# A change to a kernel

A Trainium2 kernel in raw Bass. Each change is traced through the code before it is run; then its result is given, and at the end why.

## The inputs

From the reference program:

~~~python
kernel_name = 'mk_flamingo_gated_d2_seqx_r4_6d6212'
~~~

The reference program's inputs, by name, type and shape:

~~~text
x: float32 [32, 100, 256]
ctx_1024: float32 [32, 361, 256]
g_xattn: float32 [2]
g_ffn: float32 [2]
L0_xattn_Wq: float32 [256, 256]
L0_xattn_bq: float32 [256]
L0_xattn_Wk: float32 [256, 256]
L0_xattn_bk: float32 [256]
L0_xattn_Wv: float32 [256, 256]
L0_xattn_bv: float32 [256]
L0_xattn_Wo: float32 [256, 256]
L0_xattn_bo: float32 [256]
L0_ffn_gru_w_ih: float32 [3072, 256]
L0_ffn_gru_w_hh: float32 [3072, 1024]
L0_ffn_expr_w: float32 [1024, 256]
L0_ffn_ctx_w: float32 [1024, 256]
L0_ffn_ctx_b: float32 [1024]
L0_ffn_gate_w: float32 [8, 512, 256]
L0_ffn_up_w: float32 [8, 512, 256]
L0_ffn_down_w: float32 [8, 256, 512]
L0_ffn_shared_gate_w: float32 [512, 256]
L0_ffn_shared_up_w: float32 [512, 256]
L0_ffn_shared_down_w: float32 [256, 512]
L1_ffn_router_w: float32 [256, 8]
L1_ffn_w1: float32 [8, 256, 1024]
L1_ffn_b1: float32 [8, 1024]
L1_ffn_w2: float32 [8, 1024, 256]
L1_ffn_b2: float32 [8, 256]
~~~

## The kernel

This version passes the check below. Parts that the changes do not touch are left out, as marked.

~~~python
from contextlib import ExitStack
from dataclasses import dataclass
import concourse.bass as bass
from concourse import mybir
F32 = mybir.dt.float32
F16 = mybir.dt.float16
I32 = mybir.dt.int32
U32 = mybir.dt.uint32
ALU = mybir.AluOpType
ACT = mybir.ActivationFunctionType
AX = mybir.AxisListType
P = 128
B, S, DIM = 32, 100, 256
KV, KC = 361, 121
KVP = 3 * KC
KLAST = KV - 2 * KC
KT = DIM // P
HEADS, HD = 16, 16
HG = HEADS // 4
LN_EPS = 1e-5
class Chain:
    def __init__(self, engine, semaphore, start=0):
        self.engine, self.semaphore, self.value = engine, semaphore, start
    def step(self, instruction):
        self.value = self.value + 1
        instruction.then_inc(self.semaphore, 1)
        self.engine.wait_ge(self.semaphore, self.value)
    def together(self, *instructions):
        for instruction in instructions:
            instruction.then_inc(self.semaphore, 1)
        self.value = self.value + len(instructions)
        self.engine.wait_ge(self.semaphore, self.value)
def repeat(engine, count, turn_of):
    turn_of(0)
    with engine.Fori(1, count) as i:
        turn_of(i)
# ... lines 37 to 43 stand in the diff
        stats = ctx.enter_context(nc.sbuf_tensor(f"stats_{stage}", [S, GROUP, 6], F32))
        mean_var = ctx.enter_context(nc.sbuf_tensor(f"mean_var_{stage}", [S, GROUP, 2], F32))
        stats_done = ctx.enter_context(nc.semaphore(f"stats_done_{stage}"))
# ... lines 47 to 52 stand in the diff
            def _(sp):
                for g in range(B // GROUP):
                    some = slice(g * GROUP, (g + 1) * GROUP)
# ... lines 56 to 61 stand in the diff
                on_gpsimd(pool)
        @block.vector
        def _(dve):
            for g in range(B // GROUP):
                if source is not None:
                    dve.wait_ge(rows_in[g], 16)
                for u in range(GROUP):
                    nc.vector.bn_stats(stats[:, u, :], rows[:, GROUP * g + u, :]).then_inc(stats_done, 1)
                dve.wait_ge(taken, 2 * g)
                for u in range(GROUP):
                    dve.wait_ge(stats_done, GROUP * g + u + 1)
                    nc.vector.bn_aggr(mean_var[:, u, :], stats[:, u, :]).then_inc(aggregated, 1)
                dve.wait_ge(aggregated, GROUP * g + GROUP)
                group = slice(GROUP * g, GROUP * g + GROUP)
                nc.vector.tensor_copy(mean[:, group], mean_var[:, :, 0]).then_inc(taken, 1)
                nc.vector.tensor_scalar(rstd[:, group], mean_var[:, :, 1], LN_EPS, None, ALU.add).then_inc(taken, 1)
            dve.wait_ge(taken, 2 * (B // GROUP) - 1)
            dve.wait_ge(root_ready, 1)
            nc.vector.reciprocal(rstd, rstd).then_inc(aggregated, 1)
            dve.wait_ge(aggregated, B + 1)
        @block.scalar
        def _(act):
            act.wait_ge(taken, 2 * (B // GROUP))
            nc.scalar.activation(rstd, rstd, ACT.Sqrt).then_inc(root_ready, 1)
def normalize(nc, out, rows, mean, rstd, b):
    return nc.vector.tensor_scalar(out, rows, mean[:, bass.ds(b, 1)], rstd[:, bass.ds(b, 1)], ALU.subtract, ALU.mult)
def normalized_rows_out(nc, rows, mean, rstd, h_rows, hT, ident):
    AT_ONCE = 4
    with ExitStack() as ctx:
        h = [ctx.enter_context(nc.sbuf_tensor(f"h{u}", [S, DIM], F32)) for u in range(AT_ONCE)]
        turned = [ctx.enter_context(nc.psum_tensor(f"turned{u}", [P, 512], F32)) for u in range(AT_ONCE)]
# ... lines 93 to 96 left out
        block = ctx.enter_context(nc.Block())
        @block.vector
        def _(dve):
            def turn_of(i):
                for u in range(AT_ONCE):
                    b = AT_ONCE * i + u
                    dve.wait_ge(h_stored[u], 16 * i)
                    reused(dve, h_turned, i, u, AT_ONCE)
                    normalize(nc, h[u][:], rows[:, bass.ds(b, 1), :].rearrange("p a n -> p (a n)"), mean, rstd, b).then_inc(h_ready, 1)
            repeat(dve, B // AT_ONCE, turn_of)
        @block.tensor
        def _(pe):
            def turn_of(i):
                for u in range(AT_ONCE):
                    b = AT_ONCE * i + u
                    pe.wait_ge(h_ready, b + 1)
                    reused(pe, hT_ready, i, u, AT_ONCE)
                    for k in range(KT):
                        last = nc.tensor.transpose(turned[u][:, k * S:(k + 1) * S], h[u][:, k * P:(k + 1) * P], ident[0:S, 0:S])
                    last.then_inc(h_turned, 1)
            repeat(pe, B // AT_ONCE, turn_of)
        @block.scalar
        def _(act):
            def turn_of(i):
                for u in range(AT_ONCE):
                    b = AT_ONCE * i + u
                    act.wait_ge(h_turned, b + 1)
                    nc.scalar.copy(hT[:, :, :, bass.ds(b, 1)].rearrange("p k s a -> p k (s a)"),
                                   turned[u][:, 0:KT * S].rearrange("p (k s) -> p k s", k=KT)).then_inc(hT_ready, 1)
            repeat(act, B // AT_ONCE, turn_of)
            act.wait_ge(hT_ready, B)
        @block.sync
        def _(sp):
            def turn_of(i):
                for u in range(AT_ONCE):
                    b = AT_ONCE * i + u
                    sp.wait_ge(h_ready, b + 1)
                    sp.dma_start(h_rows[bass.ds(b, 1)].rearrange("a s d -> (a s) d"), h[u][:]).then_inc(h_stored[u], 16)
            repeat(sp, B // AT_ONCE, turn_of)
            for u in range(AT_ONCE):
                sp.wait_ge(h_stored[u], 16 * (B // AT_ONCE))
def constants(nc, pool, filled, ident, one_row):
    nc.gpsimd.memset(ident[:, :], 0.0).then_inc(filled, 1)
    nc.gpsimd.memset(one_row[:, :], 1.0).then_inc(filled, 1)
    pool.wait_ge(filled, 2)
# ... lines 142 to 147 stand in the diff
        turn_of(2 * i - 1, 1, False, False)
        turn_of(2 * i, 0, False, False)
    turn_of(count - 1, (count - 1) % 2, False, True)
def at_least(engine, semaphore, value):
    if not isinstance(value, int) or value > 0:
        engine.wait_ge(semaphore, value)
def attention_weights(nc, ctx, wqT, wkT, bqk, wvT, bv, woT, bo, head_mask, g_xattn):
    def sb(name, shape):
        return ctx.enter_context(nc.sbuf_tensor("att_" + name, shape, F32))
    tiles = [sb(name, [P, KT, DIM]) for name in ("wq", "wk", "wv", "wo")]
    tiles += [sb("bq_bk", [P, 2, KT]), sb("head_mask", [P, 2]), sb("bv_all", [P, DIM]), sb("bo_gated", [P, DIM]),
              sb("gate", [P, 2])]
    sources = [wqT, wkT, wvT, woT, bqk, head_mask] + [row.partition_broadcast(P) for row in (bv, bo, g_xattn)]
    return tiles, sources
def attention(nc, rows, mean, rstd, ctxT, weights, weights_in, x1, ident,
              whh, whhT, whh_in, to_clear, cleared_rows):
    with ExitStack() as ctx:
        def sb(name, shape, dt=F32):
            return ctx.enter_context(nc.sbuf_tensor("att_" + name, shape, dt))
        def ps(name):
            return ctx.enter_context(nc.psum_tensor("att_" + name, [P, 512], F32))
        def sem(name):
            return ctx.enter_context(nc.semaphore("att_" + name))
# ... lines 171 to 211 left out
        block = ctx.enter_context(nc.Block())
# ... lines 213 to 219 left out
        def _(sp):
            def turn_of(i):
                for u in range(2):
                    b = 2 * i + u
                    if not isinstance(i, int):
                        sp.wait_ge(v_ready, 3 * (b - 1))
                    sp.dma_start(c_in[u][:], ctxT[bass.ds(b, 1)].rearrange("a p k n -> (a p) k n")).then_inc(ctx_arrived[u], 16)
            repeat(sp, B // 2, turn_of)
# ... lines 228 to 312 left out
        def _(dve):
            def normalized(b):
                at_least(dve, xnT_psum, b)
                normalize(nc, xn[:], rows_of(b), mean, rstd, b).then_inc(xn_ready, 1)
# ... lines 317 to 376 left out
        def _(pe):
            def turn_x(b):
                pe.wait_ge(xn_ready, b + 1)
                for k in range(KT):
                    done = nc.tensor.transpose(misc[:, k * S:(k + 1) * S], xn[:, k * P:(k + 1) * P], ident[0:S, 0:S])
# ... lines 382 to 408 left out
            def turn_probs(b, h):
                pe.wait_ge(p_ready, HEADS * b + h + 1)
                at_least(pe, odd_ready if h % 2 else even_ready, HEADS // 2 * b + h // 2)
                for m in range(3):
                    done = nc.tensor.transpose(turned[h % 2][0:KC, m * S:(m + 1) * S], probs[h % KEPT][:, m * KC:(m + 1) * KC], ident[0:S, 0:S])
# ... lines 414 to 426 left out
            def turn_back(b):
                pe.wait_ge(att_ready, b + 1)
                for c in range(HG):
                    done = nc.tensor.transpose(misc[0:S, c * P:(c + 1) * P], att[:, c, :], ident[:, :])
                done.then_inc(back_psum, 1)
            def turn_attn(b):
                pe.wait_ge(attn_ready, b + 1)
                for k in range(KT):
                    done = nc.tensor.transpose(misc[:, 256 + k * S:256 + (k + 1) * S],
                                               attn[:].rearrange("p h d -> p (h d)")[:, k * P:(k + 1) * P], ident[0:S, 0:S])
# ... lines 437 to 542 left out
        rows = a.shape[1]
# ... lines 544 to 549 left out
    at, rows = place_of(n)
# ... lines 551 to 553 left out
def gru(nc, whh, whh_in, wihT, hT, wcT, ctx_b, weT, states, stat, ident, last, room, shared_w, shared_sources):
    with ExitStack() as ctx:
        def sb(name, shape, dt=F32):
            return ctx.enter_context(nc.sbuf_tensor("gru_" + name, shape, dt))
        def ps(name):
            return ctx.enter_context(nc.psum_tensor("gru_" + name, [P, 512], F32))
        def sem(name):
            return ctx.enter_context(nc.semaphore("gru_" + name))
# ... lines 562 to 575 left out
        ps_e = [ps("ps_e0"), ps("ps_e1")]
# ... lines 577 to 585 left out
        with ExitStack() as first:
# ... lines 587 to 590 left out
            def _(sp):
                sp.dma_start(wc, wcT).then_inc(small_in, 16)
                for q in range(4):
                    sp.dma_start(cb[32 * q:32 * q + 32, :], ctx_b[q * GQ:(q + 1) * GQ].partition_broadcast(32)).then_inc(small_in, 16)
                sp.dma_start(wih[:], wihT).then_inc(inputs_in, 16)
                sp.dma_start(we[:], weT).then_inc(inputs_in, 16)
                sp.wait_ge(small_in, 5 * 16)
                sp.wait_ge(inputs_in, 2 * 16)
                for tile, source in shared_sources:
                    sp.dma_start(tile, source).then_inc(last.shared_in, 16)
            @block.vector
            def _(dve):
                nc.vector.tensor_reduce(x_mean[:], hT[:].rearrange("p k s b -> p k b s"), AX.X, ALU.add).then_inc(dve_own, 1)
                dve.wait_ge(dve_own, 1)
                nc.vector.tensor_scalar(x_mean[:], x_mean[:], 1.0 / S, None, ALU.mult).then_inc(mean_ready, 1)
                dve.wait_ge(small_in, 5 * 16)
                dve.wait_ge(h0_psum, 1)
                nc.vector.tensor_tensor(h[0][:], ps_n[:, 0:GQ], cb, ALU.add).then_inc(h_ready, 1)
                dve.wait_ge(h_ready, 1)
            @block.tensor
            def _(pe):
                pe.wait_ge(small_in, 5 * 16)
                pe.wait_ge(mean_ready, 1)
                for q in range(4):
                    for k in range(KT):
                        last = nc.tensor.matmul(ps_n[32 * q:32 * q + 32, 0:GQ], x_mean[:, k, :], wc[:, k, q * GQ:(q + 1) * GQ],
                                                start=(k == 0), stop=(k == KT - 1))
                last.then_inc(h0_psum, 1)
        block = ctx.enter_context(nc.Block())
# ... lines 620 to 626 left out
        def _(sp):
            def turn_of(it):
                for j in range(STEPS):
                    u = (j + 1) % 2
                    sp.wait_ge(h_ready, STEPS * it + j + 2)
                    sp.dma_start(states[bass.ds(it, 1), j].rearrange("a b (q n) -> (a q) b n", q=4), h[u][:]).then_inc(stored[u], 16)
                for u in range(2):
                    sp.wait_ge(stored[u], 16 * 2 * it + 32)
                sp.wait_ge(prod_ready, 4 * it)
                sp.dma_start(routed.rearrange("p e d -> p (e d)"),
                             states[bass.ds(it, 1)].rearrange("a j b n -> (a j b) n")).then_inc(routed_in, 16)
            repeat(sp, TILES, turn_of)
        @block.gpsimd
        def _(pool):
            def take_inputs(it, u):
                nc.gpsimd.tensor_copy(xt[u], hT[:, :, bass.ds(STEPS * it, STEPS), :]).then_inc(xt_ready, 1)
            def steps(it, u):
                for j in range(STEPS):
                    pool.wait_ge(stateT_ready[0], STEPS * it + j + 1)
                    if j == 0 and u is not None:
# ... lines 647 to 686 left out
        def _(act):
            def turn_of(it):
                for j in range(STEPS):
# ... lines 690 to 692 left out
                    if j >= 2:
                        act.wait_ge(e_done, STEPS * it + 2 * (j - 1))
                        at_least(act, prod_ready, 4 * (it - 1) + 1)
                        nc.scalar.copy(expr.rearrange("p e d -> p (e d)")[:, (j - 2) * 512:(j - 1) * 512], ps_e[j - 2][:, :]).then_inc(e_copied, 1)
# ... lines 697 to 703 left out
        def _(pe):
            pe.wait_ge(whh_in, 16 * GC)
            def steps(it, u):
                pe.wait_ge(xt_ready, it + 1)
                for j in range(STEPS):
# ... lines 709 to 720 left out
                    for half in range(2):
                        nc.tensor.transpose(ps_t[half][:, 0:P], h[j % 2][:, half * P:(half + 1) * P], ident[:, :]).then_inc(turned, 1)
                    if j % 2 == 0:
                        pe.wait_ge(e_copied, 2 * it)
                    for k in range(KT):
                        last = nc.tensor.matmul(ps_e[j // 2][:, (j % 2) * GQ:(j % 2 + 1) * GQ], xt[u][:, k, :, :].rearrange("p j b -> p (j b)"),
# ... lines 727 to 753 left out
def mixture_stage(nc, last, stat, weight, slot, tile_expert, iota_e, below, ones, ident, g_ffn, gate, hT, shared_w, experts_w,
            guT, dnT, h_rows, h_all, spare, moe_in, moe_out):
    with ExitStack() as ctx:
        def sb(name, shape, dt=F32):
            return ctx.enter_context(nc.sbuf_tensor("mix_" + name, shape, dt))
        def ps(name):
            return ctx.enter_context(nc.psum_tensor("mix_" + name, [P, 512], F32))
        def sem(name):
            return ctx.enter_context(nc.semaphore("mix_" + name))
# ... lines 763 to 806 left out
        ps_r, ps_x, ps_m, ps_y = ps("ps_r"), ps("ps_x"), ps("ps_m"), ps("ps_y")
# ... lines 808 to 810 left out
        ps_t = [ps_y, ps_m]
# ... lines 812 to 814 left out
        own, filled = sem("own"), sem("filled")
# ... lines 816 to 827 left out
        block = ctx.enter_context(nc.Block())
# ... lines 829 to 891 left out
        def _(act):
# ... lines 893 to 935 left out
            def take_y(n, u, first):
# ... lines 937 to 939 left out
                nc.scalar.copy(y[u], ps_y[:, 0:DIM]).then_inc(y_ready, 1)
# ... lines 941 to 967 left out
        def routing_steps(dve):
            v = nc.vector
            chain = Chain(dve, own)
# ... lines 971 to 1162 left out
        def _(pe):
# ... lines 1164 to 1200 left out
            def turn_x(n, u, count):
                pe.wait_ge(xs_in[u], count)
                if not isinstance(n, int) or n > 0:
                    pe.wait_ge(xT_ready, n)
                for k in range(KT):
                    done = nc.tensor.transpose(ps_x[:, k * P:(k + 1) * P], xs[u][:, k * P:(k + 1) * P], ident[:, :])
                done.then_inc(x_turned, 1)
            def up(psum, half, e, u):
                for k in range(KT):
                    done = nc.tensor.matmul(psum[:, :], xT[u][:, k, :],
# ... lines 1211 to 1213 left out
            def turn_mid(n, u):
                pe.wait_ge(mid_ready, n + 1)
                for c in range(FC):
                    done = nc.tensor.transpose(ps_m[:, c * P:(c + 1) * P], mid[u][:, c * P:(c + 1) * P], ident[:, :])
                done.then_inc(m_turned, 1)
            def down(n, e):
                pe.wait_ge(midT_ready, n + 1)
                for c in range(FC):
                    done = nc.tensor.matmul(ps_y[:, 0:DIM], midT[:, c, :],
# ... lines 1223 to 1257 left out
def combine(nc, moe_out, x1, weight, slot, gate, x2):
    with ExitStack() as ctx:
        def sb(name, shape, dt=F32):
            return ctx.enter_context(nc.sbuf_tensor("mix_" + name, shape, dt))
        def sem(name):
            return ctx.enter_context(nc.semaphore("mix_" + name))
# ... lines 1264 to 1270 left out
        own, x2_ready = sem("combine_own"), sem("x2_ready")
        x2_stored = [sem(f"x2_stored{u}") for u in range(2)]
        block = ctx.enter_context(nc.Block())
# ... lines 1274 to 1277 left out
        def _(sp):
            for g in range(GROUPS):
                u = g % 2
                if g >= 2:
                    sp.wait_ge(x2_stored[u], 16 * STEPS * (g // 2))
                sp.dma_start(shared[u][:], shared_rows[g]).then_inc(rows_in[u], 16)
                for j in range(STEPS):
                    sp.dma_start(x[u][32 * j:32 * j + 32], group_of(x1, g, j)).then_inc(rows_in[u], 16)
        @block.gpsimd
        def _(pool):
            for it in range(TILES):
                g, t = divmod(it, N)
                if g >= 2:
                    pool.wait_ge(x2_ready, it - 2 * N + 1)
                for k in range(2):
                    nc.gpsimd.indirect_dma_start(pair[g % 2][k][:, t, :], None, moe_out,
                                                 bass.IndirectOffsetOnAxis(ap=slot[:, it, k:k + 1], axis=0)).then_inc(pair_in[it % (2 * N)], 16)
        @block.vector
        def _(dve):
            chain = Chain(dve, own)
            for it in range(TILES):
                g, t = divmod(it, N)
                u = g % 2
                if t == 0:
                    dve.wait_ge(rows_in[u], 16 * (STEPS + 1) * (g // 2 + 1))
                dve.wait_ge(pair_in[it % (2 * N)], 32 * (it // (2 * N) + 1))
                for k in range(2):
                    chain.step(nc.vector.scalar_tensor_tensor(shared[u][:, t, :], pair[u][k][:, t, :], weight[:, it, k:k + 1],
                                                              shared[u][:, t, :], ALU.mult, ALU.add))
                nc.vector.scalar_tensor_tensor(x[u][:, t, :], shared[u][:, t, :], gate[:, 0:1], x[u][:, t, :],
                                               ALU.mult, ALU.add).then_inc(x2_ready, 1)
        @block.scalar
        def _(act):
            for g in range(GROUPS):
                u = g % 2
                act.wait_ge(x2_ready, N * g + N)
                for j in range(STEPS):
                    act.dma_start(group_of(x2, g, j), x[u][32 * j:32 * j + 32]).then_inc(x2_stored[u], 16)
            for u in range(2):
                act.wait_ge(x2_stored[u], 16 * STEPS * len(range(u, GROUPS, 2)))
BANDS = 4
BAND = -(-KV // BANDS)
LAST_BAND = KV - (BANDS - 1) * BAND
SKEW = 2
DSTEPS = S + SKEW * (BANDS - 1)
# ... lines 1323 to 1325 left out
def distances(nc, rows, mean, rstd, ctxT, table, ones, ident):
    AT_ONCE = 4
    with ExitStack() as ctx:
        def sb(name, shape, dt=F32):
            return ctx.enter_context(nc.sbuf_tensor("dist_" + name, shape, dt))
        def sem(name):
            return ctx.enter_context(nc.semaphore("dist_" + name))
# ... lines 1333 to 1339 left out
        ps_x = [ctx.enter_context(nc.psum_tensor(f"d_ps_x{u}", [P, 512], F32)) for u in range(AT_ONCE)]
        ps_d = [ctx.enter_context(nc.psum_tensor(f"d_ps_d{u}", [P, 512], F32)) for u in range(AT_ONCE)]
# ... lines 1342 to 1346 left out
        block = ctx.enter_context(nc.Block())
# ... lines 1348 to 1368 left out
        def _(pool):
            def turn_of(i):
                for u in range(AT_ONCE):
                    pool.wait_ge(ctx_in[u], 16 * i + 16)
                    reused(pool, summed, i, u, AT_ONCE)
                    nc.gpsimd.tensor_tensor(square[u][:], c_in[u][:, :, 0:KV], c_in[u][:, :, 0:KV], ALU.mult).then_inc(squared, 1)
            turn_of(0)
            nc.gpsimd.memset(table[:, 0:SKEW * (BANDS - 1), :], FAR).then_inc(cleared, 1)
            nc.gpsimd.memset(table[:, S:DSTEPS, :], FAR).then_inc(cleared, 1)
            nc.gpsimd.memset(table[:, SKEW * (BANDS - 1):S, LAST_BAND:BAND], FAR).then_inc(cleared, 1)
            with pool.Fori(1, B // AT_ONCE) as i:
                turn_of(i)
        @block.vector
        def _(dve):
            def turn_of(i):
                for u in range(AT_ONCE):
# ... lines 1385 to 1387 left out
                    normalize(nc, xn[u][:], rows[:, bass.ds(b, 1), :].rearrange("p a n -> p (a n)"), mean, rstd, b).then_inc(xn_ready, 1)
# ... lines 1389 to 1400 left out
        def _(act):
            def turn_of(i):
                for u in range(AT_ONCE):
                    b = AT_ONCE * i + u
                    act.wait_ge(xn_ready, b + 1)
                    reused(act, square_ready, i, u, AT_ONCE)
                    nc.scalar.activation(xx[u][:], xn[u][:], ACT.Square, accum_out=norm[u][:, 0:1]).then_inc(norm_ready, 1)
                for u in range(AT_ONCE):
                    b = AT_ONCE * i + u
                    act.wait_ge(square_ready, b + 1)
                    nc.scalar.activation(dist[u][:], dist[u][:], ACT.Sqrt).then_inc(dist_ready, 1)
            repeat(act, B // AT_ONCE, turn_of)
        @block.tensor
        def _(pe):
            def turn_of(i):
                for u in range(AT_ONCE):
# ... lines 1417 to 1419 left out
                    for k in range(KT):
                        last = nc.tensor.transpose(ps_x[u][:, k * S:(k + 1) * S], xn[u][:, k * P:(k + 1) * P], ident[0:S, 0:S])
# ... lines 1422 to 1434 left out
def align(nc, rows, table, ctx_rows, ident, g_xattn, gate):
# ... lines 1436 to 1439 left out
    with ExitStack() as ctx:
        def sb(name, shape, dt=F32):
            return ctx.enter_context(nc.sbuf_tensor("align_" + name, shape, dt))
        def sem(name):
            return ctx.enter_context(nc.semaphore("align_" + name))
        cost = sb("cost", [P, DSTEPS + 2, BAND + 1])
        least = sb("least", [P, BAND])
        diagonal_first = sb("diagonal_first", [P, DSTEPS, BAND], F16)
        leaves = sb("leaves", [P, DSTEPS, BAND], F16)
        words = DSTEPS * BAND
# ... lines 1450 to 1455 left out
        reach = sb("reach", [P, DSTEPS + 1])
# ... lines 1457 to 1462 left out
        ps_g = [ctx.enter_context(nc.psum_tensor(f"e_ps_g{u}", [P, 512], F32)) for u in range(2)]
        ps_e = [ctx.enter_context(nc.psum_tensor(f"e_ps{u}", [P, 512], F32)) for u in range(4)]
        set_up, own, edge, back_edge = sem("set_up"), sem("own"), sem("edge"), sem("back_edge")
# ... lines 1466 to 1469 left out
        block = ctx.enter_context(nc.Block())
        FORWARD = 2 * DSTEPS
        POINTERS = FORWARD + 6
# ... lines 1473 to 1489 left out
        def _(sp):
            sp.dma_start(gate[:, :], g_xattn.partition_broadcast(P)).then_inc(gate_in, 16)
            for b in range(B):
                if b >= AHEAD:
                    sp.wait_ge(summed, b - AHEAD + 1)
                sp.dma_start(c_rows[b % AHEAD][:], ctx_rows[b]).then_inc(ctx_in[b % AHEAD], 16)
        @block.vector
        def _(dve):
            v = nc.vector
            dve.wait_ge(set_up, COST_SET)
            def least_of(s):
                here = cost[:, s, :]
                v.tensor_tensor(least[:], here[:, 0:BAND], here[:, 1:BAND + 1], ALU.min).then_inc(own, 1)
            least_of(0)
            for s in range(DSTEPS):
                after = cost[:, s + 1, :]
                dve.wait_ge(own, 2 * s + 1)
                if s >= SKEW:
                    dve.wait_ge(edge, (BANDS - 1) * (s - SKEW + 1))
                v.tensor_tensor_scan(after[:, 1:BAND + 1], least[:], table[:, s, :], after[:, 0:1], ALU.min, ALU.add).then_inc(own, 1)
                dve.wait_ge(own, 2 * s + 2)
                if s + 1 < DSTEPS:
                    least_of(s + 1)
            dve.wait_ge(set_up, ALL_SET)
            chain = Chain(dve, own, FORWARD)
            before, at = cost[:, 0:DSTEPS, :], cost[:, 1:DSTEPS + 1, :]
# ... lines 1516 to 1519 left out
            chain.together(v.tensor_tensor(leaves[:], leaves[:], leaf, ALU.max),
                           v.tensor_tensor(diagonal_first[:], place[:].unsqueeze(1).to_broadcast([P, DSTEPS, BAND]), diagonal_first[:], ALU.subtract))
            chain.step(v.tensor_tensor(leaf, diagonal_first[:], leaves[:], ALU.mult))
            for n in range(DSTEPS):
                turn = masked[:, n % TURNS, :]
                v.scalar_tensor_tensor(turn[:, 0:BAND], place[:], reach[:, n:n + 1], leaf[:, DSTEPS - 1 - n, :],
                                       ALU.is_le, ALU.mult).then_inc(own, 1)
                dve.wait_ge(own, POINTERS + 2 * n + 1)
                if n >= SKEW:
                    dve.wait_ge(back_edge, (BANDS - 1) * (n - SKEW + 1))
                v.tensor_reduce(reach[:, n + 1:n + 2], turn, AX.X, ALU.max).then_inc(own, 1)
                dve.wait_ge(own, POINTERS + 2 * n + 2)
# ... lines 1532 to 1543 left out
            def add(b):
                dve.wait_ge(summed, b + 1)
                v.scalar_tensor_tensor(rows[:, b, :], ps_e[b % 4][0:S, 0:DIM], gate[0:S, 1:2], rows[:, b, :], ALU.mult, ALU.add).then_inc(added, 1)
# ... lines 1547 to 1551 left out
                for b in range(GROUP * g, GROUP * g + GROUP):
                    add(b)
            dve.wait_ge(added, B)
        @block.scalar
        def _(act):
            act.wait_ge(gate_in, 16)
            nc.scalar.activation(gate[:, :], gate[:, :], ACT.Tanh).then_inc(gate_ready, 1)
            act.wait_ge(set_up, ALL_SET)
            for s in range(DSTEPS - SKEW):
                act.wait_ge(own, 2 * s + 2)
                for r in range(1, BANDS):
                    nc.scalar.copy(cost[band(r), s + SKEW + 1, 0:1], cost[band(r - 1), s + 1, BAND:BAND + 1]).then_inc(edge, 1)
            for n in range(DSTEPS - SKEW):
                act.wait_ge(own, POINTERS + 2 * n + 2)
                for r in range(BANDS - 1):
                    nc.scalar.copy(masked[band(r), (n + SKEW) % TURNS, BAND:BAND + 1], reach[band(r + 1), n + 1:n + 2]).then_inc(back_edge, 1)
            for g in range(GROUPS):
                act.wait_ge(spread, g + 1)
                if g >= 2:
                    act.wait_ge(pick_ready, 3 * (g - 1))
                nc.scalar.copy(ends[g % 2][:, :, ::-1], ps_g[g % 2][0:KC, 0:GROUP * (S + 1)].rearrange("p (g s) -> p g s", g=GROUP)).then_inc(ends_ready, 1)
# ... lines 1573 to 1578 stand in the diff
                if g >= 2:
                    pe.wait_ge(ends_ready, g - 1)
                for k in range(GROUP):
                    b = GROUP * g + k
                    done = nc.tensor.matmul(ps_g[g % 2][0:KC, k * (S + 1):(k + 1) * (S + 1)], ident[0:B, b:b + 1].to_broadcast([B, KC]),
                                            reach[0:B, first:first + S + 1], start=True, stop=True)
                done.then_inc(spread, 1)
            spread_ends(0)
            spread_ends(1)
            for g in range(GROUPS):
                pe.wait_ge(pick_ready, 3 * g + 3)
                if g + 2 < GROUPS:
                    spread_ends(g + 2)
                for k in range(GROUP):
                    b = GROUP * g + k
                    pe.wait_ge(ctx_in[b % AHEAD], 16 * (b // AHEAD) + 16)
                    if b >= 4:
                        pe.wait_ge(added, b - 3)
                    for m in range(3):
                        done = nc.tensor.matmul(ps_e[b % 4][0:S, 0:DIM], pick[g % 2][:, m, k, :], c_rows[b % AHEAD][:, m, :],
# ... lines 1599 to 1604 left out
def route_once(nc, rows, mean, rstd, router, below, ones, ident, iota_s, xn_all, slot_put, slot_get, keep_gate, gate):
    AT_ONCE = 4
    with ExitStack() as ctx:
        def sb(name, shape, dt=F32):
            return ctx.enter_context(nc.sbuf_tensor("once_" + name, shape, dt))
        def sem(name):
            return ctx.enter_context(nc.semaphore("once_" + name))
# ... lines 1612 to 1628 left out
        ps_x = [ctx.enter_context(nc.psum_tensor(f"r_ps_x{u}", [P, 512], F32)) for u in range(AT_ONCE)]
        ps_l = ctx.enter_context(nc.psum_tensor("r_ps_l", [P, 512], F32))
        ps_rank = ctx.enter_context(nc.psum_tensor("r_ps_rank", [P, 512], F32))
        ps_total = ctx.enter_context(nc.psum_tensor("r_ps_total", [P, 512], F32))
        router_in, filled = sem("router_in"), sem("r_filled")
        xn_ready, turned, xT_ready, scored = sem("r_xn_ready"), sem("r_turned"), sem("r_xT_ready"), sem("scored")
        exp_in, exp_out, hot_ready, ranked, own = sem("r_exp_in"), sem("r_exp_out"), sem("r_hot_ready"), sem("r_ranked"), sem("r_own")
        block = ctx.enter_context(nc.Block())
        @block.sync
        def _(sp):
            sp.dma_start(wr[:], router).then_inc(router_in, 16)
            sp.wait_ge(router_in, 16)
        @block.gpsimd
        def _(pool):
            nc.gpsimd.iota(token_i[:], pattern=[[S, B]], base=TOKENS, channel_multiplier=1).then_inc(filled, 1)
            nc.gpsimd.memset(zeros[:], 0.0).then_inc(filled, 1)
            pool.wait_ge(filled, 2)
            nc.gpsimd.tensor_copy(token[:], token_i[:]).then_inc(filled, 1)
        @block.tensor
        def _(pe):
            pe.wait_ge(router_in, 16)
            def turn_of(i):
                for u in range(AT_ONCE):
# ... lines 1652 to 1654 left out
                    for k in range(KT):
                        last = nc.tensor.transpose(ps_x[u][:, k * S:(k + 1) * S], x_now[u][:, k * P:(k + 1) * P], ident[0:S, 0:S])
# ... lines 1657 to 1669 left out
        def _(act):
            def turn_of(i):
                for u in range(AT_ONCE):
                    b = AT_ONCE * i + u
                    act.wait_ge(turned, b + 1)
                    reused(act, scored, i, u, AT_ONCE)
                    nc.scalar.copy(xT[u][:].rearrange("p k s -> p (k s)"), ps_x[u][:, 0:KT * S]).then_inc(xT_ready, 1)
                    nc.scalar.copy(xn_all[:, bass.ds(b, 1), :].rearrange("p a n -> p (a n)"), x_now[u][:]).then_inc(kept, 1)
            repeat(act, B // AT_ONCE, turn_of)
            act.wait_ge(exp_in, 1)
            nc.scalar.activation(logit[:], logit[:], ACT.Exp).then_inc(exp_out, 1)
            act.wait_ge(kept, B)
        @block.vector
        def _(dve):
            v = nc.vector
            chain = Chain(dve, own)
            def turn_of(i):
                for u in range(AT_ONCE):
# ... lines 1688 to 1690 left out
                    normalize(nc, x_now[u][:], rows[:, bass.ds(b, 1), :].rearrange("p a n -> p (a n)"), mean, rstd, b).then_inc(xn_ready, 1)
# ... lines 1692 to 1724 left out
            chain.step(v.tensor_tensor(beyond[:], beyond[:], token[:], ALU.mult))
            chain.step(v.tensor_tensor(place[:], place[:], beyond[:], ALU.add))
            chain.step(v.tensor_copy(slot_put[:], place[:]))
def capacity_experts(nc, xn_all, slot_put, buffer, result, w1, b1, w2, b2, ident):
    with ExitStack() as ctx:
        def sb(name, shape, dt=F32):
            return ctx.enter_context(nc.sbuf_tensor("cap_" + name, shape, dt))
        def ps(name):
            return ctx.enter_context(nc.psum_tensor("cap_" + name, [P, 512], F32))
        def sem(name):
            return ctx.enter_context(nc.semaphore("cap_" + name))
        w1_sb = [sb(f"w1_{u}", [P, KT, F2]) for u in range(2)]
        w2_sb = [sb(f"w2_{u}", [P, F2C, DIM]) for u in range(2)]
        b2_sb = [sb(f"b2_{u}", [S, DIM]) for u in range(2)]
        b1_sb = sb("b1_sb", [P, EXPERTS, F2C])
        x = [sb(f"f_x{u}", [S, CT, DIM]) for u in range(2)]
        xT = sb("f_xT", [P, KT, CAPACITY])
        mid = sb("f_mid", [P, F2C, CAPACITY])
        y = [sb(f"f_y{u}", [S, CT, DIM]) for u in range(2)]
        ps_x = [ps(f"f_ps_x{u}") for u in range(KT)]
        ps_m = [ps(f"f_ps_m{u}") for u in range(2)]
        ps_y = [ps(f"f_ps_y{u}") for u in range(2)]
        bias_in = sem("f_bias_in")
        dispatched = sem("f_dispatched")
        x_in, loaded, stored = ([sem(f"f_{what}{u}") for u in range(2)] for what in ("x_in", "loaded", "stored"))
        turned, xT_ready, m_done, mid_ready, y_done, y_ready = (sem("f_turned"), sem("f_xT_ready"), sem("f_m_done"),
                                                               sem("f_mid_ready"), sem("f_y_done"), sem("f_y_ready"))
        block = ctx.enter_context(nc.Block())
        def one(dram, e):
            return dram[bass.ds(e, 1)]
        @block.sync
        def _(sp):
            sp.dma_start(b1_sb[:], b1).then_inc(bias_in, 16)
            def load_x(e, u):
                sp.dma_start(x[u][:], buffer[bass.ds(e * CAPACITY, CAPACITY), :].rearrange("(c s) d -> s c d", s=S)).then_inc(x_in[u], 16)
            def load_weights(e, u):
                sp.dma_start(w1_sb[u][:], one(w1, e).rearrange("a p k n -> (a p) k n")).then_inc(loaded[u], 16)
                sp.dma_start(w2_sb[u][:], one(w2, e).rearrange("a p k n -> (a p) k n")).then_inc(loaded[u], 16)
                sp.dma_start(b2_sb[u][:], one(b2, e).rearrange("a n -> (a n)").partition_broadcast(S)).then_inc(loaded[u], 16)
            for u in range(2):
                load_weights(u, u)
            sp.wait_ge(dispatched, 16 * B)
            for u in range(2):
                load_x(u, u)
            with sp.Fori(1, EXPERTS // 2) as i:
                for u in range(2):
                    sp.wait_ge(y_ready, CT * (2 * i + u - 1))
                    load_x(2 * i + u, u)
                    load_weights(2 * i + u, u)
            sp.wait_ge(bias_in, 16)
        @block.gpsimd
        def _(pool):
            for b in range(B):
                nc.gpsimd.indirect_dma_start(buffer, bass.IndirectOffsetOnAxis(ap=slot_put[:, b:b + 1], axis=0),
                                             xn_all[:, b, :], None).then_inc(dispatched, 16)
            pool.wait_ge(dispatched, 16 * B)
            def turn_of(i):
                for u in range(2):
                    e = 2 * i + u
                    pool.wait_ge(y_ready, CT * e + CT)
                    pool.dma_start(result[bass.ds(e * CAPACITY, CAPACITY), :].rearrange("(c s) d -> s c d", s=S), y[u][:]).then_inc(stored[u], 16)
            repeat(pool, EXPERTS // 2, turn_of)
            for u in range(2):
                pool.wait_ge(stored[u], 16 * (EXPERTS // 2))
        @block.tensor
        def _(pe):
            def turn_x(e, u):
                pe.wait_ge(x_in[u], 8 * (e - u) + 16)
                for k in range(KT):
# ... lines 1794 to 1799 stand in the diff
                    e = 2 * i + u
                    pe.wait_ge(loaded[u], 48 * i + 48)
                    pe.wait_ge(xT_ready, KT * e + KT)
                    for f in range(F2C):
                        n = F2C * e + f
                        if f >= 2:
                            pe.wait_ge(mid_ready, n - 1)
                        else:
                            pe.wait_ge(mid_ready, F2C * e)
                        for k in range(KT):
                            last = nc.tensor.matmul(ps_m[f % 2][:, 0:CAPACITY], w1_sb[u][:, k, f * P:(f + 1) * P], xT[:, k, :],
                                                    start=(k == 0), stop=(k == KT - 1))
                        last.then_inc(m_done, 1)
                    if u == 0 or more:
                        turn_x(e + 1, 1 - u)
                    pe.wait_ge(mid_ready, F2C * e + F2C)
                    for c in range(CT):
                        if c >= 2:
                            pe.wait_ge(y_ready, CT * e + c - 1)
                        else:
                            pe.wait_ge(y_ready, CT * e)
                        for f in range(F2C):
                            last = nc.tensor.matmul(ps_y[c % 2][0:S, 0:DIM], mid[:, f, c * S:(c + 1) * S], w2_sb[u][:, f, :],
# ... lines 1823 to 1827 left out
        def _(act):
            act.wait_ge(bias_in, 16)
            def turn_of(i):
                for u in range(2):
                    e = 2 * i + u
                    act.wait_ge(y_done, CT * e)
                    for f in range(F2C):
                        act.wait_ge(m_done, F2C * e + f + 1)
                        nc.scalar.activation(mid[:, f, :], ps_m[f % 2][:, 0:CAPACITY], ACT.Relu,
                                             bias=b1_sb[:, bass.ds(e, 1), f:f + 1].rearrange("p a n -> p (a n)")).then_inc(mid_ready, 1)
            repeat(act, EXPERTS // 2, turn_of)
        @block.vector
        def _(dve):
# ... lines 1841 to 1845 left out
            def turns_of(i, more=True):
                for u in range(2):
# ... lines 1848 to 1853 left out
                    for c in range(CT):
                        dve.wait_ge(y_done, CT * e + c + 1)
                        nc.vector.tensor_tensor(y[u][:, c, :], ps_y[c % 2][0:S, 0:DIM], b2_sb[u][:], ALU.add).then_inc(y_ready, 1)
# ... lines 1857 to 1865 left out
        block = ctx.enter_context(nc.Block())
        @block.gpsimd
        def _(pool):
            for b in range(B):
                if b >= N:
                    pool.wait_ge(out_ready, b - N + 1)
                nc.gpsimd.indirect_dma_start(got[b % N][:], None, result,
                                             bass.IndirectOffsetOnAxis(ap=slot_get[:, b:b + 1], axis=0)).then_inc(got_in[b % N], 16)
        @block.vector
        def _(dve):
            for b in range(B):
                dve.wait_ge(got_in[b % N], 16 * (b // N + 1))
                nc.vector.scalar_tensor_tensor(rows[:, b, :], got[b % N][:], keep_gate[:, b:b + 1], rows[:, b, :],
                                               ALU.mult, ALU.add).then_inc(out_ready, 1)
        @block.sync
        def _(sp):
            def turn_of(b):
                sp.wait_ge(out_ready, b + 1)
                sp.dma_start(out[bass.ds(b, 1)].rearrange("a s d -> (a s) d"),
                             rows[:, bass.ds(b, 1), :].rearrange("p a n -> p (a n)")).then_inc(out_stored, 16)
            repeat(sp, B, turn_of)
            sp.wait_ge(out_stored, 16 * B)
# ... lines 1888 to 1902 left out
        def _(pool):
            for first in starts:
                stop = first
                while stop in numbers:
                    stop += 1
                pool.dma_reset(range(first, stop))
                pool.sem_clear(range(first, stop))
def build(nc, x, ctx_rows, ctxT, wqT, wkT, bqk, wvT, bv, woT, bo, head_mask, g_xattn, g_ffn, whhT, wihT, wcT, ctx_b, weT, guT, dnT,
# ... lines 1911 to 1924 left out
    with ExitStack() as ctx:
        def sb(stack, name, shape, dt=F32, **more):
            return stack.enter_context(nc.sbuf_tensor(name, shape, dt, **more))
        ident = sb(ctx, "ident", [P, P])
# ... lines 1929 to 1937 left out
        filled = ctx.enter_context(nc.semaphore("const_filled"))
        counted = ctx.enter_context(nc.semaphore("counted"))
        with ExitStack() as mixture:
# ... lines 1941 to 1945 left out
            with ExitStack() as recurrent:
                whh = sb(recurrent, "whh", [P, GC, 3 * GD])
                with ExitStack() as first:
                    rows = sb(first, "rows_x", [S, B, DIM], side="right")
                    mean = sb(first, "mean_x", [S, B], side="right")
                    rstd = sb(first, "rstd_x", [S, B], side="right")
                    with ExitStack() as attending:
                        weights, sources = attention_weights(nc, attending, wqT, wkT, bqk, wvT, bv, woT, bo, head_mask, g_xattn)
                        def load_weights(sp):
                            for tile, source in zip(weights, sources):
                                sp.dma_start(tile[:], source).then_inc(weights_in, 16)
                        with ExitStack() as counting:
                            counted_e = sb(counting, "counted_e", [P, TILES, EXPERTS], I32)
                            counted_s = sb(counting, "counted_s", [S, B, EXPERTS], I32)
                            def make_constants(pool):
                                constants(nc, pool, filled, ident, ones)
                                constants_for_routing(nc, pool, counted, below, iota_e, iota_s, counted_e, counted_s)
                            row_statistics(nc, "x", rows, mean[:], rstd[:], source=x, on_sync=load_weights, on_gpsimd=make_constants)
                        attention(nc, rows, mean, rstd, ctxT, weights, weights_in, x1, ident,
                                  whh, whhT, whh_in, to_clear, cleared_rows)
                    row_statistics(nc, "x1", rows, mean[:], rstd[:])
                    hT = sb(recurrent, "hT", [P, KT, S, B])
                    normalized_rows_out(nc, rows, mean, rstd, h_rows, hT, ident)
                h_all = sb(recurrent, "h_all", [P, TILES, DIM])
                shared_w = sb(recurrent, "shared_w", [P, 3 * GD])
                room = h_all[:].rearrange("p t d -> p (t d)")
                last = Products(room[:, 0:GD].rearrange("p (e d) -> p e d", e=EXPERTS), room[:, GD:2 * GD].rearrange("p (e d) -> p e d", e=EXPERTS),
                                room[:, 2 * GD:4 * GD].rearrange("p (r d) -> p r d", d=RD), *last_sems)
                shared_sources = [(shared_w[:, 0:KT * 2 * FF], guT[:, EXPERTS].rearrange("p k n -> p (k n)")),
                                  (shared_w[:, KT * 2 * FF:], dnT[:, EXPERTS].rearrange("p k n -> p (k n)"))]
                gru(nc, whh, whh_in, wihT, hT, wcT, ctx_b, weT, states, stat, ident, last, room[:, 4 * GD:], shared_w, shared_sources)
                mixture_stage(nc, last, stat, weight, slot, tile_expert, iota_e, below, ones, ident, g_ffn, gate, hT, shared_w, whh,
                              guT, dnT, h_rows, h_all, room[:, 4 * GD:], moe_in, moe_out)
            combine(nc, moe_out, x1, weight, slot, gate, x2)
        clear_semaphores(nc)
        rows = sb(ctx, "rows", [S, B, DIM])
        mean = sb(ctx, "mean", [S, B])
        rstd = sb(ctx, "rstd", [S, B])
        row_statistics(nc, "x2", rows, mean[:], rstd[:], source=x2)
        with ExitStack() as alignment:
# ... lines 1986 to 1992 stand in the diff
            slot_get = sb(last, "slot_get", [S, B], U32)
            keep_gate = sb(last, "keep_gate", [S, B])
            route_once(nc, rows, mean, rstd, router, below, ones, ident, iota_s, xn_all, slot_put, slot_get, keep_gate, gate)
            capacity_experts(nc, xn_all, slot_put, buffer, result, w1, b1, w2, b2, ident)
            finish(nc, rows, result, slot_get, keep_gate, out)
def layouts(i):
    import numpy as np
    def tiles(w):
        return w.T.reshape(-1, P, w.shape[0]).transpose(1, 0, 2)
    att, ffn, moe = "L0_xattn_", "L0_ffn_", "L1_ffn_"
    ctxT = np.zeros((B, P, KT, KVP), i["ctx_1024"].dtype)
    ctxT[..., 0:KV] = i["ctx_1024"].reshape(B, KV, KT, P).transpose(0, 3, 2, 1)
    ctx_rows = np.zeros((B, KVP, DIM), i["ctx_1024"].dtype)
    ctx_rows[:, 0:KV] = i["ctx_1024"]
    ctx_rows = ctx_rows.reshape(B, 3, KC, DIM).transpose(0, 2, 1, 3)
    head_mask = np.tile(np.repeat(np.eye(2, dtype=np.float32) * -HD ** -0.5, HD, axis=0), (P // (2 * HD), 1))
    def by_strip(w):
        return w.reshape((KT, 2, 4, HD) + w.shape[1:]).swapaxes(1, 2).reshape(w.shape)
    def with_shared(name):
        return np.concatenate([i[ffn + name], i[ffn + "shared_" + name][None]])
# ... lines 2013 to 2044 left out
~~~

## The check

Each version is built for the chip and then run in the instruction-level simulator with its race detector on. The run must end, and the outputs must be finite and agree with the reference within bounds. A version can fail by a data race, a semaphore race, a deadlock, NaN or inf, wrong values, a read of memory that it has not written, or a refusal by the build. The simulator fills memory that was never written with NaN and refuses most reads of bytes that still belong to an earlier tile.

## Change 1, to the kernel above

~~~diff
--- before.py
+++ after.py
@@ -37,7 +37,7 @@
 def reused(engine, semaphore, i, u, of, per=1):
     if not isinstance(i, int):
         engine.wait_ge(semaphore, per * (of * (i - 1) + u + 1))
-def row_statistics(nc, stage, rows, mean, rstd, source=None, on_sync=None, on_gpsimd=None):
+def row_statistics(nc, stage, rows, mean, rstd, source=None, on_sync=None, on_gpsimd=None, busy_ident=None):
     with ExitStack() as ctx:
         GROUP = 8
         rows_in = [ctx.enter_context(nc.semaphore(f"rows_in_{stage}_{g}")) for g in range(B // GROUP)]
@@ -47,6 +47,7 @@
         aggregated = ctx.enter_context(nc.semaphore(f"aggregated_{stage}"))
         taken = ctx.enter_context(nc.semaphore(f"taken_{stage}"))
         root_ready = ctx.enter_context(nc.semaphore(f"root_ready_{stage}"))
+        ps_idle = ctx.enter_context(nc.psum_tensor(f"ps_idle_{stage}", [P, 512], F32))
         block = ctx.enter_context(nc.Block())
         if source is not None:
             @block.sync
@@ -56,6 +57,12 @@
                     sp.dma_start(rows[:, some, :], source[some].rearrange("b s d -> s b d")).then_inc(rows_in[g], 16)
                 if on_sync:
                     on_sync(sp)
+        if busy_ident is not None:
+            @block.tensor
+            def _(pe):
+                for b in range(0, B, 2):
+                    pe.wait_ge(stats_done, b + 1)
+                    idle_products(nc, ps_idle, busy_ident, 4)
         if on_gpsimd:
             @block.gpsimd
             def _(pool):
@@ -142,6 +149,9 @@
     nc.gpsimd.affine_select(out=ident[:, :], in_=ident[:, :], compare_op=ALU.not_equal, fill=1.0,
                             base=0, pattern=[[-1, P]], channel_multiplier=1).then_inc(filled, 1)
     pool.wait_ge(filled, 3)
+def idle_products(nc, psum, ident, count):
+    for _ in range(count):
+        nc.tensor.matmul(psum[:, 0:P], ident[:, :], ident[:, :], start=True, stop=True)
 def pipelined(engine, count, turn_of):
     turn_of(0, 0, True, False)
     with engine.Fori(1, count // 2) as i:
@@ -1573,6 +1583,9 @@
         @block.tensor
         def _(pe):
             first = SKEW * (BANDS - 1)
+            for n in range(DSTEPS - 50, DSTEPS - 4, 2):
+                pe.wait_ge(own, POINTERS + 2 * n)
+                idle_products(nc, ps_e[3], ident, 3)
             def spread_ends(g):
                 if g == 0:
                     pe.wait_ge(own, POINTERS + 2 * DSTEPS)
@@ -1794,6 +1807,9 @@
                     for c in range(CT):
                         last = nc.tensor.transpose(ps_x[k][:, c * S:(c + 1) * S], x[u][:, c, k * P:(k + 1) * P], ident[0:S, 0:S])
                     last.then_inc(turned, 1)
+            for b in range(4, B, 2):
+                pe.wait_ge(dispatched, 16 * b)
+                idle_products(nc, ps_y[0], ident, 6)
             turn_x(0, 0)
             def turns_of(i, more=True):
                 for u in range(2):
@@ -1986,7 +2002,7 @@
             table = sb(alignment, "table", [P, DSTEPS, BAND])
             distances(nc, rows, mean, rstd, ctxT, table, ones, ident)
             align(nc, rows, table, ctx_rows, ident, g_xattn, gate_x)
-        row_statistics(nc, "x3", rows, mean[:], rstd[:])
+        row_statistics(nc, "x3", rows, mean[:], rstd[:], busy_ident=ident)
         with ExitStack() as last:
             xn_all = sb(last, "xn_all", [S, B, DIM])
             slot_put = sb(last, "slot_put", [S, B], U32)
~~~

### Trace

1. Hunks in order.
 - Signature of `row_statistics`: adds `busy_ident=None`.
 - PSUM allocation: one tensor `ps_idle_{stage}`, [128, 512] F32, one 2 KiB bank, in every stage (x, x1, x2, x3).
 - New tensor block in `row_statistics`, only with `busy_ident`: waits on `stats_done`, four matmuls per turn into `ps_idle`.
 - `idle_products`: `count` matmuls of `ident` by `ident` into `psum[:, 0:P]`, no increment.
 - `align`: PE waits on `own`, three idle products into `ps_e[3]`, before `spread_ends` is first called.
 - `capacity_experts`: PE waits on `dispatched` at `16 * b`, six idle products into `ps_y[0]`, before `turn_x(0, 0)`.
 - Stage x3 passes `busy_ident=ident`.

2. Are the operands legal? `ident` is [128, 128] F32 in SBUF, allocated in the outer `ctx` of `build`. K=128, M=128, N=128; the output is 128 fp32 columns, 512 bytes of one bank. TensorE writes PSUM, `start=True, stop=True` makes each product its own group. `ident` is filled in stage x (`pool.wait_ge(filled, 3)`) and every later transpose uses it, so it is written long before x3. Legal.

3. Is there PSUM space for `ps_idle`? `row_statistics` has no other PSUM tensor in its own code, and its calls in `build` stand beside stages that open and close their PSUM tensors in their own stacks (`normalized_rows_out`, `attention`, `align`). The printed part of `build` holds no PSUM tensor over a call. One bank of eight fits.

4. Stage x3, the waits. B=32, GROUP=8. DVE increments `stats_done` once per `bn_stats`, 32 in all. PE waits for b+1 with b = 0, 2, ..., 30, so 1, 3, ..., 31. The maximum 31 is below 32. All increments come from one engine with a strict FIFO, the same kind of counted wait as `dve.wait_ge(stats_done, GROUP * g + u + 1)`. Nothing waits on PE, so no cycle. With `source=None`, DVE skips `rows_in`. Value n can only mean the first n instructions.

5. Can the last idle products of x3 run on into the next user of that bank? They carry no increment and PE's section ends without a wait for them. The bank goes to a tensor of `route_once`. Its PSUM names are `ps_x`, `ps_l`, `ps_rank`, `ps_total`. The printed use of `ps_x` starts with PE transposes, and ACT reads after `act.wait_ge(turned, b + 1)`. The Trainium skill's TensorE page states that matmuls start and complete in program order, so a reader waiting for a later PE instruction also follows the idle ones. The other three tensors' uses are left out; `ps_x[0]`, allocated first, is the natural taker. No fault shows here.

6. `align`, numbers. DSTEPS = 100 + 2·3 = 106. The range is 56, 58, ..., 100. FORWARD = 212 and POINTERS = 218. The DVE loop adds two to `own` per n: after turn n-1 it stands at POINTERS + 2n. First wait 218 + 112 = 330, a middle one (n=78) 374, last 418; `spread_ends(0)` then waits for 218 + 212 = 430. Values rise, and all are reached. `own` is driven by DVE in printed lines, with a DVE wait after each step, and ACT already waits on POINTERS + 2n + 2 in the same way.

7. Does `ps_e[3]` collide with a reader? DVE reads `ps_e[b % 4]` in `add(b)` after `dve.wait_ge(summed, b + 1)`. The first read of bank 3 is b=3, which needs products that PE issues after all idle ones. ACT reads only `ps_g`. The real group for b=3 is issued later on PE; its start flag stands in a left-out line, but the bank is reused every four b in the passing loop, which a group not starting afresh would not survive. Closed by the order on PE and `summed`.

8. `capacity_experts`, data in `ps_y[0]`. The idle products precede `turn_x(0, 0)` and thus every real product. DVE reads `ps_y[c % 2]` after `y_done`, incremented later by PE. No bank conflict or wrong value.

9. The wait on `dispatched`: can it hang? Pool issues 32 scatters, each `.then_inc(dispatched, 16)`, total 512. PE waits for 64, 96, ..., 480. The scatters do not depend on PE, so every value is reached. No hang.

10. Which increments meet these waits? The Pool loop is `for b in range(B): nc.gpsimd.indirect_dma_start(...).then_inc(dispatched, 16)` with no wait between scatters; the first wait is `pool.wait_ge(dispatched, 16 * B)`. Up to 32 DMAs are thus in flight on one semaphore. At the wait for 64, scatters 0 to 3 may have landed, or part of 3 may lag while engine increments of 4 or 5 fill the count. The Trainium skill's DMA page says exactly that two DMAs in flight sharing a semaphore let a wait for 16·(k+1) pass before DMA k has landed, and that one queue does not order completion. So the wait for 64 has no fixed set of increments.

11. Does another line order them? Is there an intermediate wait elsewhere that throttles Pool? `sp.wait_ge(dispatched, 16 * B)` and Pool's own wait both take the full 512, where every increment is needed; those are sound. Before the change no printed wait took a partial count of this semaphore. Elsewhere the kernel splits its streams: `rows_in[g]`, `ctx_in[b % AHEAD]`, `got_in[b % N]`, and `small_in` waits for all 5·16. `loaded[u]` waits for all three loads of a slot. Nothing closes the suspicion for 64 through 480.

12. Is the ambiguity harmless? The idle products read only `ident` and write a scratch bank, so no value depends on which scatter landed. Outputs stay right. The check, however, names a wait that different increments can meet as a failure in itself.

13. Weighing. Steps 2 to 8 give no failure: the new PSUM writes are ordered by PE program order, and the DVE-driven counts are exact. The remaining fault is step 10, present on every schedule by structure: fourteen PE waits at partial counts of a semaphore shared by unordered DMAs. The forecast is a semaphore race at `pe.wait_ge(dispatched, 16 * b)`, first at 64. The remaining doubt is whether the detector treats scatters of one Pool queue as ordered.

Verdict before the run: it fails with a semaphore race (chance of passing: 13 in 100).

### Result

The version failed with a semaphore race.

~~~text
SemaphoreRace: PE (I-11860) waits for semaphore $179 cap_f_dispatched >= 64, which can be met by Pool (I-11721) (incremented it to 16), Pool (I-11724) (incremented it to 32), Pool (I-11727) (incremented it to 48), Pool (I-11730) (incremented it to 64) and also by Pool (I-11796) (incremented it to 416), Pool (I-11799) (incremented it to 432), Pool (I-11802) (incremented it to 448), Pool (I-11805) (incremented it to 464): on hardware the wait may pass after either.
~~~

## Trying a fix

Step 10 found this fault. The wait for 64 on `$179 cap_f_dispatched` can be met by the scatters that bring it to 16 through 64 or by increments of later ones, listed at 416 to 464. The repair gives every awaited set of scatters its own semaphore.

~~~diff
--- before.py
+++ after.py
@@ -1759,5 +1759,6 @@
         ps_y = [ps(f"f_ps_y{u}") for u in range(2)]
         bias_in = sem("f_bias_in")
-        dispatched = sem("f_dispatched")
+        TOGETHER = 4
+        dispatched = [sem(f"f_dispatched{g}") for g in range(B // TOGETHER)]
         x_in, loaded, stored = ([sem(f"f_{what}{u}") for u in range(2)] for what in ("x_in", "loaded", "stored"))
         turned, xT_ready, m_done, mid_ready, y_done, y_ready = (sem("f_turned"), sem("f_xT_ready"), sem("f_m_done"),
@@ -1777,5 +1778,6 @@
             for u in range(2):
                 load_weights(u, u)
-            sp.wait_ge(dispatched, 16 * B)
+            for landed in dispatched:
+                sp.wait_ge(landed, 16 * TOGETHER)
             for u in range(2):
                 load_x(u, u)
@@ -1790,6 +1792,7 @@
             for b in range(B):
                 nc.gpsimd.indirect_dma_start(buffer, bass.IndirectOffsetOnAxis(ap=slot_put[:, b:b + 1], axis=0),
-                                             xn_all[:, b, :], None).then_inc(dispatched, 16)
-            pool.wait_ge(dispatched, 16 * B)
+                                             xn_all[:, b, :], None).then_inc(dispatched[b // TOGETHER], 16)
+            for landed in dispatched:
+                pool.wait_ge(landed, 16 * TOGETHER)
             def turn_of(i):
                 for u in range(2):
@@ -1808,7 +1811,7 @@
                         last = nc.tensor.transpose(ps_x[k][:, c * S:(c + 1) * S], x[u][:, c, k * P:(k + 1) * P], ident[0:S, 0:S])
                     last.then_inc(turned, 1)
-            for b in range(4, B, 2):
-                pe.wait_ge(dispatched, 16 * b)
-                idle_products(nc, ps_y[0], ident, 6)
+            for landed in dispatched[:-1]:
+                pe.wait_ge(landed, 16 * TOGETHER)
+                idle_products(nc, ps_y[0], ident, 12)
             turn_x(0, 0)
             def turns_of(i, more=True):
~~~

Each of eight semaphores receives four increments of 16, and every wait takes the full 64, so no other scatter can meet it. PE keeps 84 idle products, as seven turns of twelve instead of fourteen of six. SP and Pool still wait for all 32 scatters. Seven more semaphores are needed; numbers near 179 suggest room below 256. A left-out use of `dispatched` or a fault in another hunk remains possible, but looks unlikely. Chance of passing: 86 in 100.

The patched version passed the check.

By the diff, every wait on the eight semaphores takes a full 64 from a fixed set of four scatters, and the run reports no race. The patch cures the fault, though it was not run on a chip. PE keeps 84 idle products but is paced by four scatters instead of two, its last idle turn waiting for 28 scatters instead of a count worth 30. That left-out lines do not use `dispatched` was a guess. The hunks in `align` and stage x3 passed with the rest; neither was tested alone.

## Why change 1 failed

A wait for DMAs still in flight, at a count below the total of their semaphore, is sound only if every increment it does not count is ordered after the wait, or after the increments that it does count. DMAs in flight on one semaphore give neither order. The message names increments beyond the counted ones that can also meet the wait, which agrees with the Trainium skill's DMA page, by which an early count does not tell which DMAs have landed. Before the change, SP and Pool waited only for the full 512, which needs every increment.

On a chip only the pacing would vary: the idle products read `ident` and write `ps_y[0]` before the real products, and no data use rests on the partial count.

The trace in hindsight. Step 10 decided it, and steps 11 and 12 carried it through: only the full count was sound, and harmless data did not excuse the wait.

The result settles the doubt in step 13: the checker does not treat the increments of these scatters of one Pool queue on their shared semaphore as ordered. Step 5 guessed which tensor takes the idle bank, and steps 5 and 7 leaned on left-out lines; the patched version keeps both places and passes. No second fault was named.

To carry over. When a change adds a wait at a partial count of a semaphore that several unthrottled DMAs still in flight share, check whether a fixed set of increments can meet it; the full total is sound, and a partial count is sound only where every increment that it leaves out is ordered after the wait or after the counted increments. This check refuses any other partial count of DMAs still in flight, even where it only paces scratch work.
